# A change to a kernel

A Trainium2 kernel in raw Bass. Each change is traced through the code before it is run; then its result is given, and at the end why.

## The inputs

The reference program's inputs, by name, type and shape:

~~~text
x: float32 [64, 128, 256]
adj: int32 [64, 128, 128]
L0_gnn_attn_w: float32 [3, 512]
L0_gnn_attn_b: float32 [3]
L0_gnn_W1: float32 [3, 256, 1024]
L0_gnn_b1: float32 [3, 1024]
L0_gnn_W2: float32 [3, 1024, 256]
L0_gnn_b2: float32 [3, 256]
L0_gnn_g1: float32 [3, 256]
L0_gnn_beta1: float32 [3, 256]
L0_gnn_g2: float32 [3, 256]
L0_gnn_beta2: float32 [3, 256]
L1_gnn_W: float32 [256, 256]
L1_gnn_a: float32 [512, 1]
L2_gnn_weights: float32 [2, 256, 256]
L2_gnn_bias: float32 [16, 256]
L3_gnn_W: float32 [256, 256]
L3_gnn_b: float32 [256]
L3_gnn_attn: float32 [256, 256]
~~~

## The kernel

This version passes the check below. Parts that the changes do not touch are left out, as marked.

~~~python
import concourse.bass as bass
from concourse import mybir
from contextlib import ExitStack
F32, F16, BF16, I32 = mybir.dt.float32, mybir.dt.float16, mybir.dt.bfloat16, mybir.dt.int32
ALU, ACT, AX = mybir.AluOpType, mybir.ActivationFunctionType, mybir.AxisListType
B, N, D = 64, 128, 256
G = 4
NG = B // G
T = G * N
L = 3
KD = D // 128
H = 4 * D
KH = H // 128
STEPS = L * NG
EPS = 1e-5
SLOPE = 0.2
FAR = 9e15
WS = 64.0
HB = 3
PT_AT = 2
AGG_AT = 6
def first_network(nc, xs, ident, half, bank, x, adj, attn_w, attn_b, w1, b1_down, w2, b2, g1, beta1, g2, beta2, g1_down, beta1_down):
    ctx = ExitStack()
    with ctx:
        def sb(name, shape, dt=F32):
            return ctx.enter_context(nc.sbuf_tensor(name, shape, dt))
        def sem(name):
            return ctx.enter_context(nc.semaphore(name))
# ... lines 29 to 71 left out
        def pair(banks, g):
            return banks[g // 2][:, (g % 2) * D:(g % 2 + 1) * D]
        par_in = sem("par_in")
# ... lines 75 to 117 left out
        def _(eng):
            def load_w(l):
                eng.dma_start(stage[:, 0:2048].rearrange("p (k h) -> p k h", k=KD),
                              w1[l].rearrange("(k p) h -> p k h", p=128)).then_inc(w_in[0], 16)
                eng.dma_start(stage[:, 2048:4096].rearrange("p (k d) -> p k d", k=KH),
                              w2[l].rearrange("(k p) d -> p k d", p=128)).then_inc(w_in[1], 16)
            def load_adj(g, b):
                eng.dma_start(adji[:, b, :, :], adj[g].rearrange("g i j -> i g j")).then_inc(adj_in[b], 16)
            def load_x(g, b):
                eng.dma_start(xs[:, g, :, :], x[g].rearrange("g n d -> n g d")).then_inc(x_in[b], 16)
            load_w(0)
            load_adj(0, 0)
            load_adj(1, 1)
            load_x(0, 0)
            load_x(1, 1)
            for g in range(2, NG):
                eng.wait_ge(adj_used, g - 1)
                load_adj(g, g % 2)
            for l in range(1, L):
                eng.wait_ge(w_used, (KD + 1) * l)
                eng.wait_ge(w_split, (KD + 1) * l)
                eng.wait_ge(shift_ready, l)
                load_w(l)
            for g in range(NG):
                eng.wait_ge(x_in[g % 2], 16 * (g // 2 + 1))
                eng.sem_inc(x_ready, 1)
                if g + 2 < NG:
                    load_x(g + 2, g % 2)
            with eng.Fori(NG, STEPS) as s:
                eng.wait_ge(x_stored, s - (NG - 1))
                eng.sem_inc(x_ready, 1)
        @block.gpsimd
        def _(eng):
            eng.memset(ident[:, :], 0.0).then_inc(init_chain, 1)
            eng.memset(half[:, :], -0.5).then_inc(const_ready, 1)
            eng.wait_ge(init_chain, 1)
            eng.affine_select(out=ident[:, :], in_=ident[:, :], compare_op=ALU.not_equal, fill=1.0,
                              base=0, pattern=[[-1, 128]], channel_multiplier=1).then_inc(const_ready, 1)
            for tile, src in ((aw, attn_w), (g1b, g1), (betab, beta1), (junk_b2, b2), (g2b, g2), (beta2b, beta2)):
                eng.dma_start(tile[:, :, :], src.partition_broadcast(128)).then_inc(par_in, 16)
            eng.dma_start(ab[:, :], attn_b.partition_broadcast(128)).then_inc(par_in, 16)
            for tile, src in ((b1c, b1_down), (g1c, g1_down), (beta1c, beta1_down)):
                eng.dma_start(tile[:, :, :], src).then_inc(par_in, 16)
            eng.wait_ge(par_in, 16 * 10)
            eng.tensor_tensor(out=betab[:, :, :], in0=betab[:, :, :], in1=junk_b2[:, :, :], op=ALU.add)\
               .then_inc(hb_chain, 1)
            def wide(t, l):
                return t[:, l, :].unsqueeze(1).to_broadcast([128, G, D])
            def root(var_ready, rstd_ready, ve, rstd, s):
                eng.wait_ge(var_ready, s + 1)
                eng.tensor_tensor(out=rstd[:, :], in0=ve[:, :], in1=half[:, :], op=ALU.pow).then_inc(rstd_ready, 1)
            def gain1(s, l):
                eng.wait_ge(z_ready, s + 1)
                eng.tensor_tensor(out=hb[:, s & 1, :, :], in0=z[:, :, :], in1=wide(g1b, l), op=ALU.mult)\
                   .then_inc(hb_chain, 1)
                eng.wait_ge(hb_chain, s + 2)
                eng.tensor_tensor(out=hb[:, s & 1, :, :], in0=hb[:, s & 1, :, :], in1=wide(betab, l), op=ALU.add)\
                   .then_inc(hb_ready, 1)
            def gain2(s, slot, l):
                eng.wait_ge(z2_ready, s + 1)
                eng.tensor_tensor(out=xs[:, slot, :, :], in0=z2[:, :, :], in1=wide(g2b, l), op=ALU.mult)\
                   .then_inc(x_chain, 1)
                eng.wait_ge(x_chain, s + 1)
                eng.tensor_tensor(out=xs[:, slot, :, :], in0=xs[:, slot, :, :], in1=wide(beta2b, l), op=ALU.add)\
                   .then_inc(x_stored, 1)
            root(var1_ready, rstd1_ready, ve1, rstd1, 0)
            gain1(0, 0)
            def step(t, first=False, last=False):
                if not first:
                    u = t - 1
                    root(var2_ready, rstd2_ready, ve2, rstd2, u)
                    gain2(u, u & (NG - 1), layer(u))
                if not last:
                    s = t + 1
                    root(var1_ready, rstd1_ready, ve1, rstd1, s)
                    gain1(s, layer(s))
            step(0, first=True)
            with eng.Fori(1, STEPS - 1) as t:
                step(t)
            step(STEPS - 1, last=True)
            root(var2_ready, rstd2_ready, ve2, rstd2, STEPS - 1)
            gain2(STEPS - 1, NG - 1, L - 1)
# ... lines 200 to 210 left out
            def exps(s):
                eng.wait_ge(scores_ready, s + 1)
                for g in range(G):
                    ins = eng.activation(v[:, g, :], v[:, g, :], ACT.Exp, bias=nm[:, g:g + 1],
                                         accum_out=rs[:, g:g + 1])
                ins.then_inc(exp_done, 1)
# ... lines 217 to 253 left out
            def spread(s):
                eng.wait_ge(cols_done, 2 * G * (s + 1))
                for g in range(G):
                    ins = eng.matmul(sp[:, g * N:(g + 1) * N], sij[:, G + g:G + g + 1].to_broadcast([128, 128]),
                                     ident[:, :], start=True, stop=True)
                ins.then_inc(spread_ready, 1)
# ... lines 260 to 264 left out
            def gather(s, slot, first=False):
                eng.wait_ge(pt_copied, s + 1)
                eng.wait_ge(x_ready, s + 1)
                if not first:
                    eng.wait_ge(htl_done, KD * s)
                for g in range(G):
                    eng.matmul(pair(agg, g), pts[:, g, :], xs[:, slot, g, :], start=True, stop=True)\
                       .then_inc(agg_ready, 1)
# ... lines 273 to 321 left out
            def step(t, l, first=False, more=2):
                up(t, l, first, more)
                for g in range(G):
                    down(t, l, g, first)
                    if g == 1 and more >= 2:
                        spread(t + 2)
                    if g == G - 2 and more >= 1:
                        heads(t + 1)
# ... lines 330 to 399 left out
            def moments(zt, st, mv, ve, chain, base, var_ready):
                for g in range(G):
                    eng.wait_ge(chain, base + G + g)
                    eng.bn_stats(st[:, g, :], zt[:, g, :]).then_inc(chain, 1)
                    if g:
                        ins = eng.bn_aggr(mv[:, g - 1, :], st[:, g - 1, :])
                ins.then_inc(chain, 1)
                eng.wait_ge(chain, base + 2 * G + 1)
                eng.tensor_scalar(ve[:, 0:G - 1], mv[:, 0:G - 1, 1], EPS, None, ALU.add)
                eng.bn_aggr(mv[:, G - 1, :], st[:, G - 1, :]).then_inc(chain, 1)
                eng.wait_ge(chain, base + 2 * G + 2)
                eng.tensor_scalar(ve[:, G - 1:G], mv[:, G - 1:G, 1], EPS, None, ALU.add).then_inc(var_ready, 1)
# ... lines 412 to 468 left out
            def step(t, first=False, more=2):
                if not first:
                    residual2(t - 1, 1)
                    norm2(t - 1)
                gelu_low(t, 0)
                gelu_low(t, 1)
                if not first:
                    norm2_end(t - 1)
                for m in range(2, KH):
                    gelu_low(t, m)
                    if m >= KH - 1 - G and m < KH - 1 and more >= 2:
                        cols(t + 2, (t + 2) & (NG - 1), layer(t + 2), [m - (KH - 1 - G)])
                if more >= 1:
                    recip(t + 1)
                    gathered(t + 1, (t + 1) & (NG - 1))
                    norm1(t + 1)
                if more >= 2:
                    scores(t + 2, layer(t + 2))
                if more >= 1:
                    norm1_end(t + 1)
                if more >= 2:
                    scores_end(t + 2, (t + 2) & (NG - 1))
                if more >= 1:
                    head_low(t + 1)
                residual2(t, 0, first)
# ... lines 494 to 501 left out
def wait(eng, sem, value):
    if not isinstance(value, int) or value > 0:
        eng.wait_ge(sem, value)
def other_networks(nc, xs, ident, half, bank, x, adj, w1g, a1g, w2g, bias, w3, b3_down, b3, attn3, out):
    ctx = ExitStack()
    with ctx:
        def sb(name, shape, dt=F32):
            return ctx.enter_context(nc.sbuf_tensor(name, shape, dt))
        sems = {}
        def sem(name):
            sems[name] = ctx.enter_context(nc.semaphore(name))
            return sems[name]
        wf = sb("wf", [128, KD, D])
        ab2 = sb("ab2", [128, 2, D])
        wa = sb("wa", [128, KD, 2])
        wm2 = sb("wm2", [128, 2, KD, D])
        wm = sb("wm", [128, KD, D])
        biasm = sb("biasm", [128, D])
        wb = sb("wb", [128, KD, D])
        wat = sb("wat", [128, KD, D])
        bb = sb("bb", [128, D])
        bc = sb("bc", [128, KD])
        identb = sb("identb", [128, 128], BF16)
        pick = sb("pick", [128, 4, 32], BF16)
        xin = sb("xin", [128, 2, G, D])
        adji = sb("adji2", [128, 2, G, N], I32)
        lab = sb("lab", [128, 4, G, N], BF16)
        r1 = sb("r1", [128, G, D])
        u1 = sb("u1", [128, G, D])
        u1t = sb("u1t", [128, KD, T])
        wh = sb("wh", [128, G, D])
        ec = sb("ec", [128, 2 * G])
# ... lines 534 to 542 left out
        negf = sb("negf", [128, G, D])
        posf = sb("posf", [128, G, D])
        r2 = sb("r2", [128, G, D])
        u2 = sb("u2", [128, G, D])
        u2t = sb("u2t", [128, KD, T])
        labt = sb("labt", [128, T], BF16)
        hot = sb("hot", [128, 16, T], BF16)
        cnt = sb("cnt", [128, T])
        r3 = sb("r3", [128, G, D])
        u3 = sb("u3", [128, G, D])
        u3t = sb("u3t", [128, KD, T])
        hh = sb("hh", [128, G, D])
        hht = sb("hht", [128, KD, T])
        hat = sb("hat", [128, KD, T])
# ... lines 557 to 561 left out
        ptb = sb("ptb", [128, G, N])
        negb = sb("negb", [128, G, D])
        posb = sb("posb", [128, G, D])
        y = sb("y", [128, G, D])
        class Norm:
            def __init__(self, name):
                self.st = sb(name + "_st", [128, G, 6])
                self.mv = sb(name + "_mv", [128, G, 2])
# ... lines 570 to 579 left out
        n1, n2, n3, n4 = Norm("n1"), Norm("n2"), Norm("n3"), Norm("n4")
        fp, fs = bank[0:2], bank[2]
        mp = bank[3:5]
        bp, bs = bank[5:7], bank[7]
        def pair(banks, g):
            return banks[g // 2][:, (g % 2) * D:(g % 2 + 1) * D]
        def flat(t):
            return t[:, :, :].rearrange("p a b -> p (a b)")
        def half_of(t, i):
            return t[:, 2 * i:2 * i + 2, :].rearrange("p g d -> p (g d)")
        par_in = sem("par2_in")
# ... lines 591 to 598 left out
        u1_turned, u1t_done = sem("u1_turned"), sem("u1t_done")
# ... lines 600 to 610 left out
        fneg, fpos, fexpn = sem("fneg"), sem("fpos"), sem("fexpn")
        fsum = sem("fsum")
        u2_raw = sem("u2_raw")
        lab_turned, labt_done = sem("lab_turned"), sem("labt_done")
        hot_ready = sem("hot_ready")
        cnt_ready, cnt_done = sem("cnt_ready"), sem("cnt_done")
        u2_turned, u2t_done = sem("u2_turned"), sem("u2t_done")
        mout = sem("mout")
        r3_ready = sem("r3_ready")
        u3_turned, u3t_done = sem("u3_turned"), sem("u3t_done")
        hht_ready, hht_done = sem("hht_ready"), sem("hht_done")
        hat_ready, hat_done = sem("hat_ready"), sem("hat_done")
        hh_ready, hh_done = sem("hh_ready"), sem("hh_done")
# ... lines 624 to 628 left out
        bturn, bturn_done = sem("bturn"), sem("bturn_done")
        bagg = sem("bagg")
        bneg, bpos, bexpn = sem("bneg"), sem("bpos"), sem("bexpn")
        bsum = sem("bsum")
        y_raw = sem("y_raw")
        out_done = sem("out_done")
        block = ctx.enter_context(nc.Block())
        def steps(eng, step):
            for i in range(-3, 1):
                step(i)
            with eng.Fori(1, NG - 3) as i:
                step(i)
            for i in range(NG - 3, NG + 1):
                step(i)
        def there(s):
            return not isinstance(s, int) or 0 <= s < NG
        @block.sync
        def _(eng):
            for dst, src in (
                (wf[:, :, :], w1g.rearrange("(k p) o -> p k o", p=128)),
                (ab2[:, :, :], a1g.partition_broadcast(128)),
                (wm2[:, :, :, :].rearrange("p w k o -> p (w k) o"), w2g.rearrange("(w k p) o -> p (w k) o", p=128, k=KD)),
                (wb[:, :, :], w3.rearrange("(k p) o -> p k o", p=128)),
                (wat[:, :, :], attn3.rearrange("(k p) o -> p k o", p=128)),
                (bb[:, :], b3.partition_broadcast(128)),
                (bc[:, :], b3_down),
            ):
                eng.dma_start(dst, src).then_inc(par_in, 16)
            eng.wait_ge(const_ready, 1)
            for c in range(4):
                eng.dma_start(biasm[32 * c:32 * c + 4, :], bias[c]).then_inc(par_in, 16)
            def load(s, b):
                eng.dma_start(adji[:, b, :, :], adj[s].rearrange("g i j -> i g j")).then_inc(adj_in[b], 16)
                eng.dma_start(xin[:, b, :, :], x[s].rearrange("g n d -> n g d")).then_inc(x_in[b], 16)
            def store(s):
                eng.wait_ge(n4.done, s + 1)
                eng.dma_start(out[s].rearrange("g n d -> n g d"), y[:, :, :]).then_inc(out_done, 16)
            load(0, 0)
            load(1, 1)
            for s in range(2, 6):
                eng.wait_ge(lab_ready, s - 1)
                eng.wait_ge(r1_ready, s - 1)
                load(s, s % 2)
            with eng.Fori(0, (NG - 6) // 2) as h:
                for b in range(2):
                    eng.wait_ge(lab_ready, 2 * h + 5 + b)
                    eng.wait_ge(r1_ready, 2 * h + 5 + b)
                    load(2 * h + 6 + b, b)
                    store(2 * h + b)
            for s in range(NG - 6, NG):
                store(s)
            eng.wait_ge(out_done, 16 * NG)
        @block.gpsimd
        def _(eng):
            eng.memset(biasm[:, :], 0.0).then_inc(const_ready, 1)
            eng.memset(pick[:, :, :], 0.0).then_inc(pick_chain, 1)
            eng.tensor_copy(identb[:, :], ident[:, :]).then_inc(const_ready, 1)
            eng.wait_ge(pick_chain, 1)
            eng.affine_select(out=pick[:, :, :], in_=pick[:, :, :], compare_op=ALU.not_equal, fill=1.0,
                              base=0, pattern=[[1, 4], [-1, 32]], channel_multiplier=0).then_inc(const_ready, 1)
            def root(n, s, shift=False):
                if there(s):
                    eng.wait_ge(n.var_ready, s + 1)
                    eng.tensor_tensor(out=n.rstd[:, :], in0=n.ve[:, :], in1=half[:, :], op=ALU.pow)\
                       .then_inc(n.rstd_ready, 1)
                    if shift:
                        eng.tensor_scalar(n.drop[:, :], n.mv[:, :, 0], -1.0, None, ALU.mult)\
                           .then_inc(n.drop_ready, 1)
                        eng.wait_ge(n.rstd_ready, s + 1)
                        eng.wait_ge(n.drop_ready, s + 1)
                        eng.tensor_tensor(out=n.shift[:, :], in0=n.drop[:, :], in1=n.rstd[:, :], op=ALU.mult)\
                           .then_inc(n.shift_ready, 1)
            def enter(s, b):
                if there(s):
                    eng.wait_ge(adj_in[b], 16 * (s // 2 + 1) if isinstance(s, int) else ((s >> 1) + 1) * 16)
                    wait(eng, n1.done, s)
                    wait(eng, bscores, s - 3)
                    eng.tensor_copy(lab[:, s & 3, :, :], adji[:, b, :, :]).then_inc(lab_ready, 1)
                    eng.wait_ge(x_in[b], 16 * (s // 2 + 1) if isinstance(s, int) else ((s >> 1) + 1) * 16)
                    eng.tensor_tensor(out=r1[:, :, :], in0=xin[:, b, :, :], in1=xs[:, s, :, :], op=ALU.add)\
                       .then_inc(r1_ready, 1)
            def add_pos(s, total, total_ready, pos, pos_ready, raw):
                if there(s):
                    eng.wait_ge(total_ready, s + 1)
                    eng.wait_ge(pos_ready, s + 1)
                    eng.tensor_tensor(out=total[:, :, :], in0=total[:, :, :], in1=pos[:, :, :], op=ALU.add)\
                       .then_inc(raw, 1)
            def step(i, b):
                add_pos(i - 1, y, bsum, posb, bpos, y_raw)
                root(n2, i + 1)
                enter(i + 3, b)
                root(n1, i + 3, shift=True)
                root(n4, i - 1, shift=True)
                add_pos(i + 2, r2, fsum, posf, fpos, u2_raw)
                root(n3, i + 1)
            for i in range(-3, 1):
                step(i, (i + 3) % 2)
            with eng.Fori(0, (NG - 4) // 2) as h:
                step(2 * h + 1, 0)
                step(2 * h + 2, 1)
            for i in range(NG - 3, NG + 1):
                step(i, 0)
        @block.scalar
        def _(eng):
            eng.wait_ge(par_in, 16 * 11)
            def banks_out(s, banks, ready, dst, done, bias_col=None):
                if there(s):
                    for k in range(2):
                        eng.wait_ge(ready, 2 * s + k + 1)
                        if bias_col is None:
                            eng.activation(dst(k), banks[k][:, :], ACT.Copy).then_inc(done, 1)
                        else:
                            eng.activation(dst(k), banks[k][:, :], ACT.Identity, bias=bias_col[:, k:k + 1])\
                               .then_inc(done, 1)
            def one_out(s, src, ready, dst, done):
                if there(s):
                    eng.wait_ge(ready, s + 1)
                    eng.activation(dst, src, ACT.Copy).then_inc(done, 1)
            def exps(s, vt, nm, rs, scores_ready, done):
                if there(s):
                    eng.wait_ge(scores_ready, s + 1)
                    for g in range(G):
                        ins = eng.activation(vt[:, g, :], vt[:, g, :], ACT.Exp, bias=nm[:, g:g + 1],
                                             accum_out=rs[:, g:g + 1])
                    ins.then_inc(done, 1)
            def elu(s, banks, agg_ready, ri, ri_ready, pos, pos_ready, neg, neg_ready, expn, raw):
                if there(s):
                    eng.wait_ge(ri_ready, s + 1)
                    wait(eng, raw, s)
                    for g in range(G):
                        eng.wait_ge(agg_ready, G * s + g // 2 * 2 + 2)
                        eng.wait_ge(neg_ready, 2 * s + g // 2 + 1)
                        ins = eng.activation(pos[:, g, :], pair(banks, g), ACT.Relu, scale=ri[:, g:g + 1])
                    ins.then_inc(pos_ready, 1)
                    eng.activation(flat(neg), flat(neg), ACT.Exp).then_inc(expn, 1)
            def normed(s, n, src, dst, readers):
                if there(s):
                    eng.wait_ge(n.shift_ready, s + 1)
                    for reader, count in readers:
                        wait(eng, reader, count)
                    for g in range(G):
                        ins = eng.activation(dst[:, g, :], src[:, g, :], ACT.Identity, scale=n.rstd[:, g:g + 1],
                                             bias=n.shift[:, g:g + 1])
                    ins.then_inc(n.done, 1)
            def step(i):
                banks_out(i + 2, fp, u1_turned, lambda k: u1t[:, k, :], u1t_done)
                elu(i - 1, bp, bagg, rib, bri, posb, bpos, negb, bneg, bexpn, y_raw)
                one_out(i + 1, mp[0][:, :].bitcast(BF16)[:, 0:T], lab_turned, labt[:, :], labt_done)
                banks_out(i + 2, fp, wh_ready, lambda k: half_of(wh, k), wh_done)
                one_out(i + 2, fs[:, 0:2 * G], ec_ready, ec[:, :], ec_done)
                banks_out(i, bp, u3_turned, lambda k: u3t[:, k, :], u3t_done)
                exps(i + 2, vf, nmf, rsf, fscores, fexp)
                banks_out(i, bp, hht_ready, lambda k: hht[:, k, :], hht_done, bc)
                one_out(i + 1, mp[1][:, :], cnt_ready, cnt[:, :], cnt_done)
                banks_out(i + 1, mp, u2_turned, lambda k: u2t[:, k, :], u2t_done)
                banks_out(i, bp, hat_ready, lambda k: hat[:, k, :], hat_done)
                normed(i - 1, n4, y, y, [])
                one_out(i + 2, fs[:, :], fturn, flat(ptf), fturn_done)
                exps(i, vb, nmb, rsb, bscores, bexp)
                elu(i + 2, fp, fagg, rif, fri, posf, fpos, negf, fneg, fexpn, u2_raw)
                normed(i + 3, n1, r1, u1, [(fsum, i + 3), (u1_turned, 2 * (i + 3))])
                one_out(i, bs[:, :], bturn, flat(ptb), bturn_done)
            steps(eng, step)
        @block.tensor
        def _(eng):
            eng.wait_ge(par_in, 16 * 11)
            eng.wait_ge(const_ready, 3)
            eng.wait_ge(wa_ready, 5)
            def turn_features(s, src, src_ready, banks, turned, bank_free, free_count):
                if there(s):
                    eng.wait_ge(src_ready, s + 1)
                    wait(eng, bank_free, free_count)
                    for k in range(KD):
                        for g in range(G):
                            ins = eng.transpose(banks[k][:, g * N:(g + 1) * N], src[:, g, k * 128:(k + 1) * 128],
                                                ident[:, :])
                        ins.then_inc(turned, 1)
            def turn_probs(s, src, src_ready, bank_, turned):
                if there(s):
                    eng.wait_ge(src_ready, s + 1)
                    for g in range(G):
                        ins = eng.transpose(bank_[:, g * N:(g + 1) * N], src[:, g, :], ident[:, :])
                    ins.then_inc(turned, 1)
            def turn_labels(s):
                if there(s):
                    eng.wait_ge(lab_ready, s + 1)
                    wait(eng, r3_ready, 2 * s)
                    for g in range(G):
                        ins = eng.transpose(mp[0][:, :].bitcast(BF16)[:, g * N:(g + 1) * N],
                                            lab[:, s & 3, g, :], identb[:, :])
                    ins.then_inc(lab_turned, 1)
            def project(s):
                if there(s):
# ... lines 822 to 825 left out
                                             start=(k == 0), stop=(k == KD - 1))
                        if g % 2:
                            ins.then_inc(wh_ready, 1)
                    wait(eng, fturn_done, s)
                    for g in range(G):
                        for k in range(KD):
                            ins = eng.matmul(fs[:, 2 * g:2 * g + 2], u1t[:, k, g * N:(g + 1) * N], wa[:, k, :],
                                             start=(k == 0), stop=(k == KD - 1))
                    ins.then_inc(ec_ready, 1)
            def spread(s):
                if there(s):
                    eng.wait_ge(ec_done, s + 1)
                    for g in range(G):
                        ins = eng.matmul(fs[:, g * N:(g + 1) * N],
                                         ec[:, 2 * g + 1:2 * g + 2].to_broadcast([128, 128]), ident[:, :],
                                         start=True, stop=True)
                    ins.then_inc(fspread, 1)
            def gather(s, pt, pt_done, feats, feats_done, feats_count, banks, ready):
                if there(s):
                    eng.wait_ge(pt_done, s + 1)
                    eng.wait_ge(feats_done, feats_count)
                    for g in range(G):
                        eng.matmul(pair(banks, g), pt[:, g, :], feats[:, g, :], start=True, stop=True)\
                           .then_inc(ready, 1)
            def count(s):
                if there(s):
                    for q in range(4):
                        eng.wait_ge(hot_ready, 4 * s + q + 1)
                        for c in range(4):
                            ins = eng.matmul(mp[1][32 * c:32 * c + 32, :], pick[:, q, :], hot[:, 4 * q + c, :],
                                             start=(q == 0), stop=(q == 3), tile_position=(0, 32 * c))
                    ins.then_inc(cnt_ready, 1)
            def mid(s):
                if there(s):
                    eng.wait_ge(u2t_done, 2 * s + 2)
                    eng.wait_ge(cnt_done, s + 1)
                    for g in range(G):
                        for k in range(KD):
                            eng.matmul(pair(mp, g), u2t[:, k, g * N:(g + 1) * N], wm[:, k, :],
                                       start=(k == 0), stop=False)
                        ins = eng.matmul(pair(mp, g), cnt[:, g * N:(g + 1) * N], biasm[:, :], start=False, stop=True)
                        if g % 2:
                            ins.then_inc(mout, 1)
            def across(s, w, src, src_done, done):
                if there(s):
                    eng.wait_ge(src_done, 2 * s + 2)
                    for o in range(KD):
                        for k in range(KD):
                            ins = eng.matmul(bp[o][:, :], w[:, k, o * 128:(o + 1) * 128], src[:, k, :],
                                             start=(k == 0), stop=(k == KD - 1))
                        ins.then_inc(done, 1)
            def along(s):
                if there(s):
                    eng.wait_ge(hat_done, 2 * s + 2)
                    for g in range(G):
                        for k in range(KD):
                            ins = eng.matmul(pair(bp, g), u3t[:, k, g * N:(g + 1) * N], wb[:, k, :],
                                             start=(k == 0), stop=(k == KD - 1))
                        if g % 2:
                            ins.then_inc(hh_ready, 1)
            def back_scores(s):
                if there(s):
                    wait(eng, bturn_done, s)
                    for g in range(G):
                        for k in range(KD):
                            ins = eng.matmul(bs[:, g * N:(g + 1) * N], hat[:, k, g * N:(g + 1) * N],
                                             hht[:, k, g * N:(g + 1) * N], start=(k == 0), stop=(k == KD - 1))
                    ins.then_inc(bsc, 1)
            def step(i):
                f, m, b = i + 2, i + 1, i
                turn_features(f, u1, n1.done, fp, u1_turned, fpos, f)
                turn_labels(m)
                project(f)
                turn_features(b, u3, n3.done, bp, u3_turned, bpos, b)
                spread(f)
                across(b, wb, u3t, u3t_done, hht_ready)
                count(m)
                if there(m):
                    eng.wait_ge(labt_done, m + 1)
                    eng.wait_ge(cnt_done, m + 1)
                turn_features(m, u2, n2.done, mp, u2_turned, r3_ready, 2 * m)
                across(b, wat, hht, hht_done, hat_ready)
                along(b)
                back_scores(b)
                turn_probs(f, vf, ftop, fs, fturn)
                gather(f, ptf, fturn_done, wh, wh_done, 2 * f + 2, fp, fagg)
                mid(m)
                turn_probs(b, vb, bexp, bs, bturn)
                gather(b, ptb, bturn_done, hh, hh_done, 2 * b + 2, bp, bagg)
            steps(eng, step)
        @block.vector
        def _(eng):
            eng.wait_ge(par_in, 16 * 11)
            eng.tensor_tensor(out=flat(wm), in0=wm2[:, 0, :, :].rearrange("p k o -> p (k o)"),
                              in1=wm2[:, 1, :, :].rearrange("p k o -> p (k o)"), op=ALU.add).then_inc(wa_ready, 1)
            for k in range(KD):
                for a in range(2):
# ... lines 923 to 925 left out
            eng.wait_ge(wa_ready, 5)
            def moments(s, n, src, ready):
                if there(s):
                    eng.wait_ge(ready, s + 1)
                    base = (G + 2) * s
                    for g in range(G):
                        if g:
                            eng.wait_ge(n.chain, base + g)
                        eng.bn_stats(n.st[:, g, :], src[:, g, :]).then_inc(n.chain, 1)
                        if g:
                            ins = eng.bn_aggr(n.mv[:, g - 1, :], n.st[:, g - 1, :])
                    ins.then_inc(n.chain, 1)
                    eng.wait_ge(n.chain, base + G + 1)
                    eng.tensor_scalar(n.ve[:, 0:G - 1], n.mv[:, 0:G - 1, 1], EPS, None, ALU.add)
                    eng.bn_aggr(n.mv[:, G - 1, :], n.st[:, G - 1, :]).then_inc(n.chain, 1)
                    eng.wait_ge(n.chain, base + G + 2)
                    eng.tensor_scalar(n.ve[:, G - 1:G], n.mv[:, G - 1:G, 1], EPS, None, ALU.add)\
                       .then_inc(n.var_ready, 1)
            def normed(s, n, src, dst, readers=()):
                if there(s):
                    eng.wait_ge(n.rstd_ready, s + 1)
                    for reader, count in readers:
                        wait(eng, reader, count)
                    for g in range(G):
                        ins = eng.tensor_scalar(dst[:, g, :], src[:, g, :], n.mv[:, g, 0:1], n.rstd[:, g:g + 1],
                                                ALU.subtract, ALU.mult)
                    ins.then_inc(n.done, 1)
            def hots(s):
                if there(s):
                    eng.wait_ge(labt_done, s + 1)
                    wait(eng, cnt_ready, s)
                    for l in range(16):
                        ins = eng.tensor_scalar(hot[:, l, :], labt[:, :], float(l), None, ALU.is_equal)
                        if l % 4 == 3:
                            ins.then_inc(hot_ready, 1)
# ... lines 961 to 999 left out
            def negatives(s, banks, agg_ready, ri, ri_ready, neg, neg_ready):
                if there(s):
                    eng.wait_ge(ri_ready, s + 1)
                    for g in range(G):
                        eng.wait_ge(agg_ready, G * s + g // 2 * 2 + 2)
                        ins = eng.tensor_scalar(neg[:, g, :], pair(banks, g), ri[:, g:g + 1], 0.0, ALU.mult, ALU.min)
                        if g % 2:
                            ins.then_inc(neg_ready, 1)
            def less_one(s, neg, expn, base, dst, sum_ready, readers=()):
                if there(s):
                    eng.wait_ge(expn, s + 1)
                    for reader, count in readers:
                        wait(eng, reader, count)
                    eng.scalar_tensor_tensor(out=flat(dst), in0=flat(neg), scalar=-1.0, in1=flat(base),
                                             op0=ALU.add, op1=ALU.add).then_inc(sum_ready, 1)
            def mid_sum(s):
                if there(s):
                    for k in range(2):
                        eng.wait_ge(mout, 2 * s + k + 1)
                        eng.scalar_tensor_tensor(out=half_of(r3, k), in0=half_of(u2, k), scalar=2.0,
                                                 in1=mp[k][:, :], op0=ALU.mult, op1=ALU.add).then_inc(r3_ready, 1)
            def add_bias(s):
                if there(s):
                    for k in range(2):
                        eng.wait_ge(hh_ready, 2 * s + k + 1)
                        eng.tensor_tensor(out=hh[:, 2 * k:2 * k + 2, :],
                                          in0=bp[k][:, :].rearrange("p (g d) -> p g d", g=2),
                                          in1=bb[:, :].unsqueeze(1).to_broadcast([128, 2, D]), op=ALU.add)\
                           .then_inc(hh_done, 1)
            def back_softmax(s):
                if there(s):
                    eng.tensor_scalar(mkb[:, :, :], lab[:, s & 3, :, :], 0.0, -3e38, ALU.is_equal, ALU.mult)\
                       .then_inc(bchain, 1)
                    eng.wait_ge(bchain, 2 * s + 1)
                    wait(eng, bturn, s)
                    eng.wait_ge(bsc, s + 1)
                    eng.tensor_tensor(out=vb[:, :, :], in0=mkb[:, :, :],
                                      in1=bs[:, :].rearrange("p (g n) -> p g n", g=G), op=ALU.add).then_inc(bchain, 1)
                    eng.wait_ge(bchain, 2 * s + 2)
                    eng.tensor_reduce(nmb[:, :], vb[:, :, :], AX.X, ALU.max, negate=True).then_inc(bscores, 1)
            def back_recip(s):
                if there(s):
                    eng.wait_ge(bexp, s + 1)
                    eng.reciprocal(rib[:, :], rsb[:, :]).then_inc(bri, 1)
            def step(i):
                f, m, b = i + 2, i + 1, i
                negatives(b - 1, bp, bagg, rib, bri, negb, bneg)
                less_one(b - 1, negb, bexpn, u3, y, bsum, [(out_done, 16 * (b - 1))])
                normed(b, n3, r3, u3, [(bsum, b), (u3_turned, 2 * b)])
                moments(m, n2, r2, u2_raw)
                front_scores(f)
                normed(m, n2, r2, u2, [(u2_turned, 2 * m)])
                hots(m)
                largest(f)
                moments(f + 1, n1, r1, r1_ready)
                moments(b - 1, n4, y, y_raw)
                add_bias(b)
                back_softmax(b)
                negatives(f, fp, fagg, rif, fri, negf, fneg)
                back_recip(b)
                less_one(f, negf, fexpn, u1, r2, fsum)
                if there(m):
                    mid_sum(m)
                    eng.wait_ge(r3_ready, 2 * m + 2)
                moments(m, n3, r3, n2.done)
            steps(eng, step)
def layer(s):
    return s // NG if isinstance(s, int) else (s >> (NG.bit_length() - 1)).with_bounds(min_val=0, max_val=L - 1)
# ... lines 1068 to 1070 left out
def build(nc, x, adj, first, others, out):
    with (
        nc.sbuf_tensor("xs", [128, NG, G, D], F32) as xs,
        nc.sbuf_tensor("ident", [128, 128], F32) as ident,
        nc.sbuf_tensor("half", [128, G], F32) as half,
        ExitStack() as ctx,
    ):
        bank = [ctx.enter_context(nc.psum_tensor(f"bank{i}", [128, T], F32)) for i in range(8)]
        first_network(nc, xs, ident, half, bank, x, adj, *first)
        other_networks(nc, xs, ident, half, bank, x, adj, *others, out)
def kernel(**inputs):
# ... lines 1082 to 1086 left out
    def give(name, shape=None, order=None, as_name=None):
        a = np.asarray(inputs[name])
        if shape:
            a = a.reshape(shape)
        if order:
            a = a.transpose(order)
        name = "in_" + (as_name or name)
        arrays[name] = np.ascontiguousarray(a)
        return nc.dram_tensor(name, a.shape, mybir.dt.from_np(a.dtype), kind="ExternalInput").ap()
# ... lines 1096 to 1098 left out
    adj = give("adj", (NG, G, N, N))
# ... lines 1100 to 1102 left out
    others = [give("L1_gnn_W"), give("L1_gnn_a", (2, D)),
              give("L2_gnn_weights", (2, D, D), (0, 2, 1)).rearrange("w i o -> (w i) o"),
              give("L2_gnn_bias", (4, 4, D), (1, 0, 2)),
              give("L3_gnn_W", None, (1, 0)), give("L3_gnn_b", (KD, 128), (1, 0), "b3_down"), give("L3_gnn_b"),
              give("L3_gnn_attn")]
    out = nc.dram_tensor("out", (NG, G, N, D), F32, kind="ExternalOutput").ap()
    build(nc, x, adj, first, others, out)
# ... lines 1110 to 1112 left out
~~~

## The check

Each version is built for the chip and then run in the instruction-level simulator with its race detector on. The run must end, and the outputs must be finite and agree with the reference within bounds. A version can fail by a data race, a semaphore race, a deadlock, NaN or inf, wrong values, a read of memory that it has not written, or a refusal by the build. The simulator fills memory that was never written with NaN and refuses most reads of bytes that still belong to an earlier tile.

## Change 1, to the kernel above

~~~diff
--- before.py
+++ after.py
@@ -502,7 +502,7 @@
 def wait(eng, sem, value):
     if not isinstance(value, int) or value > 0:
         eng.wait_ge(sem, value)
-def other_networks(nc, xs, ident, half, bank, x, adj, w1g, a1g, w2g, bias, w3, b3_down, b3, attn3, out):
+def other_networks(nc, xs, ident, half, bank, x, adj, w1g, a1g, w2g, bias, w3, b3_down, attn3, out):
     ctx = ExitStack()
     with ctx:
         def sb(name, shape, dt=F32):
@@ -512,14 +512,11 @@
             sems[name] = ctx.enter_context(nc.semaphore(name))
             return sems[name]
         wf = sb("wf", [128, KD, D])
-        ab2 = sb("ab2", [128, 2, D])
         wa = sb("wa", [128, KD, 2])
-        wm2 = sb("wm2", [128, 2, KD, D])
         wm = sb("wm", [128, KD, D])
         biasm = sb("biasm", [128, D])
         wb = sb("wb", [128, KD, D])
         wat = sb("wat", [128, KD, D])
-        bb = sb("bb", [128, D])
         bc = sb("bc", [128, KD])
         identb = sb("identb", [128, 128], BF16)
         pick = sb("pick", [128, 4, 32], BF16)
@@ -527,7 +524,7 @@
         adji = sb("adji2", [128, 2, G, N], I32)
         lab = sb("lab", [128, 4, G, N], BF16)
         r1 = sb("r1", [128, G, D])
-        u1 = sb("u1", [128, G, D])
+        u1 = [sb(f"u1_{i}", [128, G, D]) for i in range(2)]
         u1t = sb("u1t", [128, KD, T])
         wh = sb("wh", [128, G, D])
         ec = sb("ec", [128, 2 * G])
@@ -549,7 +546,7 @@
         hot = sb("hot", [128, 16, T], BF16)
         cnt = sb("cnt", [128, T])
         r3 = sb("r3", [128, G, D])
-        u3 = sb("u3", [128, G, D])
+        u3 = [sb(f"u3_{i}", [128, G, D]) for i in range(2)]
         u3t = sb("u3t", [128, KD, T])
         hh = sb("hh", [128, G, D])
         hht = sb("hht", [128, KD, T])
@@ -563,6 +560,8 @@
         negb = sb("negb", [128, G, D])
         posb = sb("posb", [128, G, D])
         y = sb("y", [128, G, D])
+        wm2 = y[:, :, :].rearrange("p (w k) o -> p w k o", k=KD)
+        ab2 = negb[:, 0:2, :]
         class Norm:
             def __init__(self, name):
                 self.st = sb(name + "_st", [128, G, 6])
@@ -634,12 +633,13 @@
         out_done = sem("out_done")
         block = ctx.enter_context(nc.Block())
         def steps(eng, step):
-            for i in range(-3, 1):
-                step(i)
-            with eng.Fori(1, NG - 3) as i:
-                step(i)
+            for i in range(-3, 3):
+                step(i, i % 2)
+            with eng.Fori(0, (NG - 6) // 2) as h:
+                step(2 * h + 3, 1)
+                step(2 * h + 4, 0)
             for i in range(NG - 3, NG + 1):
-                step(i)
+                step(i, i % 2)
         def there(s):
             return not isinstance(s, int) or 0 <= s < NG
         @block.sync
@@ -647,10 +647,9 @@
             for dst, src in (
                 (wf[:, :, :], w1g.rearrange("(k p) o -> p k o", p=128)),
                 (ab2[:, :, :], a1g.partition_broadcast(128)),
-                (wm2[:, :, :, :].rearrange("p w k o -> p (w k) o"), w2g.rearrange("(w k p) o -> p (w k) o", p=128, k=KD)),
+                (y[:, :, :], w2g.rearrange("(w k p) o -> p (w k) o", p=128, k=KD)),
                 (wb[:, :, :], w3.rearrange("(k p) o -> p k o", p=128)),
                 (wat[:, :, :], attn3.rearrange("(k p) o -> p k o", p=128)),
-                (bb[:, :], b3.partition_broadcast(128)),
                 (bc[:, :], b3_down),
             ):
                 eng.dma_start(dst, src).then_inc(par_in, 16)
@@ -713,24 +712,18 @@
                     eng.wait_ge(pos_ready, s + 1)
                     eng.tensor_tensor(out=total[:, :, :], in0=total[:, :, :], in1=pos[:, :, :], op=ALU.add)\
                        .then_inc(raw, 1)
-            def step(i, b):
+            def step(i, own):
+                root(n3, i)
                 add_pos(i - 1, y, bsum, posb, bpos, y_raw)
                 root(n2, i + 1)
-                enter(i + 3, b)
+                enter(i + 3, 1 - own)
                 root(n1, i + 3, shift=True)
                 root(n4, i - 1, shift=True)
                 add_pos(i + 2, r2, fsum, posf, fpos, u2_raw)
-                root(n3, i + 1)
-            for i in range(-3, 1):
-                step(i, (i + 3) % 2)
-            with eng.Fori(0, (NG - 4) // 2) as h:
-                step(2 * h + 1, 0)
-                step(2 * h + 2, 1)
-            for i in range(NG - 3, NG + 1):
-                step(i, 0)
+            steps(eng, step)
         @block.scalar
         def _(eng):
-            eng.wait_ge(par_in, 16 * 11)
+            eng.wait_ge(par_in, 16 * 10)
             def banks_out(s, banks, ready, dst, done, bias_col=None):
                 if there(s):
                     for k in range(2):
@@ -770,28 +763,29 @@
                         ins = eng.activation(dst[:, g, :], src[:, g, :], ACT.Identity, scale=n.rstd[:, g:g + 1],
                                              bias=n.shift[:, g:g + 1])
                     ins.then_inc(n.done, 1)
-            def step(i):
+            def step(i, own):
                 banks_out(i + 2, fp, u1_turned, lambda k: u1t[:, k, :], u1t_done)
+                one_out(i + 1, mp[0][:, :].bitcast(BF16)[:, 0:T], lab_turned, labt[:, :], labt_done)
                 elu(i - 1, bp, bagg, rib, bri, posb, bpos, negb, bneg, bexpn, y_raw)
-                one_out(i + 1, mp[0][:, :].bitcast(BF16)[:, 0:T], lab_turned, labt[:, :], labt_done)
                 banks_out(i + 2, fp, wh_ready, lambda k: half_of(wh, k), wh_done)
+                banks_out(i, bp, u3_turned, lambda k: u3t[:, k, :], u3t_done)
                 one_out(i + 2, fs[:, 0:2 * G], ec_ready, ec[:, :], ec_done)
-                banks_out(i, bp, u3_turned, lambda k: u3t[:, k, :], u3t_done)
+                banks_out(i, bp, hht_ready, lambda k: hht[:, k, :], hht_done, bc)
                 exps(i + 2, vf, nmf, rsf, fscores, fexp)
-                banks_out(i, bp, hht_ready, lambda k: hht[:, k, :], hht_done, bc)
                 one_out(i + 1, mp[1][:, :], cnt_ready, cnt[:, :], cnt_done)
+                banks_out(i, bp, hat_ready, lambda k: hat[:, k, :], hat_done)
                 banks_out(i + 1, mp, u2_turned, lambda k: u2t[:, k, :], u2t_done)
-                banks_out(i, bp, hat_ready, lambda k: hat[:, k, :], hat_done)
-                normed(i - 1, n4, y, y, [])
                 one_out(i + 2, fs[:, :], fturn, flat(ptf), fturn_done)
+                banks_out(i, bp, hh_ready, lambda k: half_of(hh, k), hh_done)
                 exps(i, vb, nmb, rsb, bscores, bexp)
                 elu(i + 2, fp, fagg, rif, fri, posf, fpos, negf, fneg, fexpn, u2_raw)
-                normed(i + 3, n1, r1, u1, [(fsum, i + 3), (u1_turned, 2 * (i + 3))])
                 one_out(i, bs[:, :], bturn, flat(ptb), bturn_done)
+                normed(i + 3, n1, r1, u1[1 - own], [(fsum, i + 2), (u1_turned, 2 * (i + 2))])
+                normed(i - 1, n4, y, y, [])
             steps(eng, step)
         @block.tensor
         def _(eng):
-            eng.wait_ge(par_in, 16 * 11)
+            eng.wait_ge(par_in, 16 * 10)
             eng.wait_ge(const_ready, 3)
             eng.wait_ge(wa_ready, 5)
             def turn_features(s, src, src_ready, banks, turned, bank_free, free_count):
@@ -826,6 +820,8 @@
                                              start=(k == 0), stop=(k == KD - 1))
                         if g % 2:
                             ins.then_inc(wh_ready, 1)
+            def score_columns(s):
+                if there(s):
                     wait(eng, fturn_done, s)
                     for g in range(G):
                         for k in range(KD):
@@ -855,32 +851,31 @@
                             ins = eng.matmul(mp[1][32 * c:32 * c + 32, :], pick[:, q, :], hot[:, 4 * q + c, :],
                                              start=(q == 0), stop=(q == 3), tile_position=(0, 32 * c))
                     ins.then_inc(cnt_ready, 1)
-            def mid(s):
+            def mid(s, a):
                 if there(s):
                     eng.wait_ge(u2t_done, 2 * s + 2)
                     eng.wait_ge(cnt_done, s + 1)
-                    for g in range(G):
+                    for g in (2 * a, 2 * a + 1):
                         for k in range(KD):
                             eng.matmul(pair(mp, g), u2t[:, k, g * N:(g + 1) * N], wm[:, k, :],
                                        start=(k == 0), stop=False)
                         ins = eng.matmul(pair(mp, g), cnt[:, g * N:(g + 1) * N], biasm[:, :], start=False, stop=True)
                         if g % 2:
                             ins.then_inc(mout, 1)
-            def across(s, w, src, src_done, done):
+            def across(s, o, w, src, src_done, done):
                 if there(s):
                     eng.wait_ge(src_done, 2 * s + 2)
-                    for o in range(KD):
+                    for k in range(KD):
+                        ins = eng.matmul(bp[o][:, :], w[:, k, o * 128:(o + 1) * 128], src[:, k, :],
+                                         start=(k == 0), stop=(k == KD - 1))
+                    ins.then_inc(done, 1)
+            def turn_back(s):
+                if there(s):
+                    eng.wait_ge(hat_done, 2 * s + 2)
+                    for g in range(G):
                         for k in range(KD):
-                            ins = eng.matmul(bp[o][:, :], w[:, k, o * 128:(o + 1) * 128], src[:, k, :],
-                                             start=(k == 0), stop=(k == KD - 1))
-                        ins.then_inc(done, 1)
-            def along(s):
-                if there(s):
-                    eng.wait_ge(hat_done, 2 * s + 2)
-                    for g in range(G):
-                        for k in range(KD):
-                            ins = eng.matmul(pair(bp, g), u3t[:, k, g * N:(g + 1) * N], wb[:, k, :],
-                                             start=(k == 0), stop=(k == KD - 1))
+                            ins = eng.transpose(pair(bp, g)[:, k * 128:(k + 1) * 128], hht[:, k, g * N:(g + 1) * N],
+                                                ident[:, :])
                         if g % 2:
                             ins.then_inc(hh_ready, 1)
             def back_scores(s):
@@ -891,31 +886,35 @@
                             ins = eng.matmul(bs[:, g * N:(g + 1) * N], hat[:, k, g * N:(g + 1) * N],
                                              hht[:, k, g * N:(g + 1) * N], start=(k == 0), stop=(k == KD - 1))
                     ins.then_inc(bsc, 1)
-            def step(i):
+            def step(i, own):
                 f, m, b = i + 2, i + 1, i
-                turn_features(f, u1, n1.done, fp, u1_turned, fpos, f)
+                turn_features(f, u1[own], n1.done, fp, u1_turned, fpos, f)
+                gather(b - 1, ptb, bturn_done, hh, hh_done, 2 * b, bp, bagg)
                 turn_labels(m)
                 project(f)
-                turn_features(b, u3, n3.done, bp, u3_turned, bpos, b)
+                turn_features(b, u3[own], n3.done, bp, u3_turned, bpos, b)
+                score_columns(f)
+                across(b, 0, wb, u3t, u3t_done, hht_ready)
                 spread(f)
-                across(b, wb, u3t, u3t_done, hht_ready)
+                across(b, 1, wb, u3t, u3t_done, hht_ready)
                 count(m)
+                across(b, 0, wat, hht, hht_done, hat_ready)
+                across(b, 1, wat, hht, hht_done, hat_ready)
                 if there(m):
                     eng.wait_ge(labt_done, m + 1)
                     eng.wait_ge(cnt_done, m + 1)
                 turn_features(m, u2, n2.done, mp, u2_turned, r3_ready, 2 * m)
-                across(b, wat, hht, hht_done, hat_ready)
-                along(b)
                 back_scores(b)
                 turn_probs(f, vf, ftop, fs, fturn)
+                turn_back(b)
                 gather(f, ptf, fturn_done, wh, wh_done, 2 * f + 2, fp, fagg)
-                mid(m)
+                mid(m, 0)
                 turn_probs(b, vb, bexp, bs, bturn)
-                gather(b, ptb, bturn_done, hh, hh_done, 2 * b + 2, bp, bagg)
+                mid(m, 1)
             steps(eng, step)
         @block.vector
         def _(eng):
-            eng.wait_ge(par_in, 16 * 11)
+            eng.wait_ge(par_in, 16 * 10)
             eng.tensor_tensor(out=flat(wm), in0=wm2[:, 0, :, :].rearrange("p k o -> p (k o)"),
                               in1=wm2[:, 1, :, :].rearrange("p k o -> p (k o)"), op=ALU.add).then_inc(wa_ready, 1)
             for k in range(KD):
@@ -1018,14 +1017,6 @@
                         eng.wait_ge(mout, 2 * s + k + 1)
                         eng.scalar_tensor_tensor(out=half_of(r3, k), in0=half_of(u2, k), scalar=2.0,
                                                  in1=mp[k][:, :], op0=ALU.mult, op1=ALU.add).then_inc(r3_ready, 1)
-            def add_bias(s):
-                if there(s):
-                    for k in range(2):
-                        eng.wait_ge(hh_ready, 2 * s + k + 1)
-                        eng.tensor_tensor(out=hh[:, 2 * k:2 * k + 2, :],
-                                          in0=bp[k][:, :].rearrange("p (g d) -> p g d", g=2),
-                                          in1=bb[:, :].unsqueeze(1).to_broadcast([128, 2, D]), op=ALU.add)\
-                           .then_inc(hh_done, 1)
             def back_softmax(s):
                 if there(s):
                     eng.tensor_scalar(mkb[:, :, :], lab[:, s & 3, :, :], 0.0, -3e38, ALU.is_equal, ALU.mult)\
@@ -1041,27 +1032,26 @@
                 if there(s):
                     eng.wait_ge(bexp, s + 1)
                     eng.reciprocal(rib[:, :], rsb[:, :]).then_inc(bri, 1)
-            def step(i):
+            def step(i, own):
                 f, m, b = i + 2, i + 1, i
+                if there(b):
+                    eng.wait_ge(r3_ready, 2 * b + 2)
+                moments(b, n3, r3, n2.done)
                 negatives(b - 1, bp, bagg, rib, bri, negb, bneg)
-                less_one(b - 1, negb, bexpn, u3, y, bsum, [(out_done, 16 * (b - 1))])
-                normed(b, n3, r3, u3, [(bsum, b), (u3_turned, 2 * b)])
+                normed(b, n3, r3, u3[own], [(bsum, b - 1), (u3_turned, 2 * b - 2)])
+                less_one(b - 1, negb, bexpn, u3[1 - own], y, bsum, [(out_done, 16 * (b - 1))])
+                hots(m)
                 moments(m, n2, r2, u2_raw)
                 front_scores(f)
-                normed(m, n2, r2, u2, [(u2_turned, 2 * m)])
-                hots(m)
+                normed(m, n2, r2, u2, [(r3_ready, 2 * m), (u2_turned, 2 * m)])
                 largest(f)
+                back_softmax(b)
                 moments(f + 1, n1, r1, r1_ready)
-                moments(b - 1, n4, y, y_raw)
-                add_bias(b)
-                back_softmax(b)
                 negatives(f, fp, fagg, rif, fri, negf, fneg)
                 back_recip(b)
-                less_one(f, negf, fexpn, u1, r2, fsum)
-                if there(m):
-                    mid_sum(m)
-                    eng.wait_ge(r3_ready, 2 * m + 2)
-                moments(m, n3, r3, n2.done)
+                less_one(f, negf, fexpn, u1[own], r2, fsum, [(n2.done, f)])
+                moments(b - 1, n4, y, y_raw)
+                mid_sum(m)
             steps(eng, step)
 def layer(s):
     return s // NG if isinstance(s, int) else (s >> (NG.bit_length() - 1)).with_bounds(min_val=0, max_val=L - 1)
@@ -1103,7 +1093,7 @@
     others = [give("L1_gnn_W"), give("L1_gnn_a", (2, D)),
               give("L2_gnn_weights", (2, D, D), (0, 2, 1)).rearrange("w i o -> (w i) o"),
               give("L2_gnn_bias", (4, 4, D), (1, 0, 2)),
-              give("L3_gnn_W", None, (1, 0)), give("L3_gnn_b", (KD, 128), (1, 0), "b3_down"), give("L3_gnn_b"),
+              give("L3_gnn_W", None, (1, 0)), give("L3_gnn_b", (KD, 128), (1, 0), "b3_down"),
               give("L3_gnn_attn")]
     out = nc.dram_tensor("out", (NG, G, N, D), F32, kind="ExternalOutput").ap()
     build(nc, x, adj, first, others, out)
~~~

### Trace

1. Hunks, in order.
- `other_networks` drops `b3`, `bb`, and the separate `ab2` and `wm2`. It views `wm2` in `y` and `ab2` in `negb`. `u1` and `u3` become lists of two.
- `steps` passes `own` and unrolls by two. The sync engine loads one tensor fewer, so the `par_in` waits go from 11 to 10.
- gpsimd: `root(n3, i)` now leads the step, and `enter` uses buffer `1 - own`.
- scalar: reordered. It gains a copy `bp` -> `hh` on `hh_ready`/`hh_done`. `normed` n1 waits for `fsum, i + 2` and `u1_turned, 2 * (i + 2)`.
- tensor: `score_columns` is split from `project`, `mid` and `across` are split by bank, and `along` becomes `turn_back`. The `bp` gather moves into the next step, and `back_scores` now precedes `turn_back`.
- vector: `add_bias` goes, `moments` n3 moves to the next step, and `less_one`, `normed`, `hots` and `mid_sum` are reordered with new counts.
- `kernel` gives one input fewer.

2. Step coverage. NG = 64/4 = 16. The static trips are -3..2. Fori has h = 0..4 and gives `2 * h + 3` and `2 * h + 4`, so 3..12. The tail is 13..16. Every step runs once, and `own` equals i mod 2 throughout (3 -> 1, 4 -> 0, 12 -> 0). `enter(i + 3, 1 - own)` at i = -3 has own 1, so buffer 0, matching `load(0, 0)`. At i = 12 it is s = 15, buffer 1. This closes.

3. Setup. The DMA count is 6 + 4 = 10, matching `16 * 10`. `y` is [128, 4, 256], viewed as w = 2, k = 2. Vector reads `wm2` and waits for `wa_ready` at 5 before any step. `y` is first rewritten by `less_one(0)` in step 1 and `negb` by `negatives(0)` in step 1, both on vector. The reads of `ab2` are in left-out lines 923 to 925, so they are not judged; `wa_ready` reaching 5 follows them.

4. Does `u1` with two buffers need the old counts? At i = 5, scalar writes s = 8 into u1[0], last used by s = 6. `fsum` >= 7 means `less_one(6)` is done, and `u1_turned` >= 14 means features 6 are turned. For `u3` at b = 5, `bsum` >= 4 covers `less_one(3)` and `u3_turned` >= 8 covers turn 3. The parities agree (`u3[1 - own]` for b-1). Closed.

5. Can n3 statistics come late? `moments(b, n3, ...)` follows a wait for `r3_ready` at 2b+2, which `mid_sum(b)` supplies at the end of step b-1. `root(n3, i)` is first on gpsimd in the step, so `normed(b, n3, ...)` is served. `less_one(f)` rewrites `r2` after `n2.done` >= f, which is `normed(m)` with m = f-1. `normed` n2 waits for `r3_ready` at 2m, so `mid_sum(m-1)` has read `u2`. Closed.

6. Banks `bp` in step 5. `gather(4)` waits for `hh_done` >= 10 and `bturn_done` >= 5, so the scalar copies of both banks are over. `turn_features(5)` waits for `bpos` >= 5, and `elu` waits for `neg_ready` before its reads, so scalar and vector do not meet there. `across(.., wb)` waits for `u3t_done` at 12, `across(.., wat)` for `hht_done` at 12, and `turn_back` for `hat_done` at 12. `hh_ready` is incremented at g = 1, with the other bank still to be written, and at g = 3, when both are. Values: `hht` holds W3 u3 plus `bc`, and its 128x128 blocks transpose to rows n, columns k*128, which is `hh` with bias. All of this is legal fp32 into PSUM.

7. Banks `mp`. `turn_labels(m)` waits for `r3_ready` 2m, so both banks are free for labels and count. `turn_features(m)` waits for `labt_done` and `cnt_done`. `mid(m, 0)` fills mp[0] and `mid(m, 1)` fills mp[1], while `mid_sum` reads only the signalled bank. Closed.

8. Removed block: `along(s)` carried `eng.wait_ge(hat_done, 2 * s + 2)` and stood before `back_scores(s)`. `back_scores` itself has only `wait(eng, bturn_done, s)`, yet it reads `hat[:, k, ...]` and `hht[:, k, ...]`. In the new order the same `hat_done` wait sits in `turn_back(b)`, issued after `back_scores(b)`. Is `hat` covered by anything between? For `hht`, `across(b, 0, wat, ...)` waits for `hht_done` 2b+2, so that operand is ordered. For `hat`, the waits that follow `across(b, 1, wat, ...)` are examined one by one:
- `labt_done` m+1: the scalar copy comes near the start of the step, before the `hat` copies.
- `cnt_done` m+1: scalar issues `one_out(... cnt_done)` immediately before `banks_out(i, bp, hat_ready, ...)`, so it covers neither `hat` copy.
- `n2.done` m+1: vector `normed(m)`, fed by gpsimd `root(n2)`. In the printed lines its predecessors need scalar's `elu(b-1)`, nothing after the `hat` copies of b.
- `r3_ready` 2m belongs to the previous step.
- `bturn_done` b is the copy of probabilities b-1, one step earlier.

None implies `hat_done` 2b+2.

9. Hand run, i = 15: m = 16 and f = 17 are absent, so `turn_features(m)` and both waits of `if there(m)` vanish. Tensor issues `across(15, 1, wat, ...)`, whose completion makes `hat_ready` 32, then goes straight to `back_scores(15)` with `bturn_done` >= 15, long since met. Scalar is only then allowed to copy bp[1] to hat[:, 1]. Tensor reads hat[:, 1] beside that write and would take block 14's values. At i = 0, the wait for `n2.done` at 2 probably delays the tensor engine past the copy, so the bytes may be right, but no semaphore orders write and read. The Trainium skill's architecture overview states that engines run independently and synchronize only through semaphores, so being slower in time is no order.

10. Could the write be ordered after the read, at least? `hat` copies for b wait for `hat_ready` 2b+1, which precedes the read in tensor order. So write and read are free against each other in every step.

11. Remaining places. `ptb` is rewritten after `bturn` b+1, which follows `gather(b-1)` on tensor. `hh` is rewritten after `hh_ready`, also after that gather. `lab` slot s&3 is guarded by `bscores` s-3. The scalar sequence ec copy, then hht copies, matches tensor's `spread` between the two `across` calls, so no cycle appears there. The left-out `front_scores` and the start of `project` are not judged.

12. Weighing. The unordered read of `hat` by `back_scores` against scalar's `banks_out(..., hat_done)` exists on every schedule and should be met at step 0 by the race detector. Wrong values in step 15, or a refused read of an unwritten `hat` in step 0, would be consequences ranked behind it. The forecast is a data race in SBUF on `hat`.

Verdict before the run: it fails with a data race (chance of passing: 4 in 100).

### Result

The version failed with a data race.

~~~text
RaceCondition: Single-core race (core 0)
READ(hat) without proper synchronization with prior op WRITE(hat) which is Activation instruction #1175, but this READ is only synchronized with Activation instructions through #1174.
Prior Instruction I-2906 : ACT Activation wait:S[hat_ready]>=1 out=[dt.float32@hat_set:[[1024, 128], [1, 512]]] in=[dt.float32@bank5_set:[[512, 128], [1, 512]], 0, 1, 0] func=ActivationFunctionType.Copy  update:S[hat_done]++1
Current Instruction I-3816 :  PE Matmult out=[dt.float32@bank7_set:[[512, 128], [1, 128]]] in=[dt.float32@hht_set:[[1024, 128], [1, 128]], dt.float32@hat_set:[[1024, 128], [1, 128]]] start_tensor_calc=True stop_tensor_calc=False tile_size=(128, 128) tile_position=(0, 0) 
~~~

## Trying a fix

Step 8 found this. The message pairs scalar's block-0 write of `hat` (wait `hat_ready`>=1) with the `bank7` matmul of `back_scores`; activation #1175 is that write, #1174 the last one ordered. A `hat_done` wait of `2 * s + 2` must precede those matmuls, covering both halves.

~~~diff
--- before.py
+++ after.py
@@ -881,4 +881,5 @@
             def back_scores(s):
                 if there(s):
+                    eng.wait_ge(hat_done, 2 * s + 2)
                     wait(eng, bturn_done, s)
                     for g in range(G):
~~~

Two `hat` copies per block make `2 * s + 2` exact, and both precede anything on scalar that needs `back_scores(s)`. Tensor has already issued both `across(.., wat)` calls, `spread` and `count`, which feed scalar up to those copies, so no cycle appears. The new order of `bp`, `hh`, `ptb`, `u1` and `u3` holds on a recount. The left-out lines of `front_scores` and `project` could still hide a second race. Chance of passing: 82 in 100.

The patched version passed the check.

The pass confirms that the added `hat_done` wait closes the race and that the count `2 * s + 2` causes no deadlock in the simulator; the patched version was not run on a chip. It cures the fault and keeps all of the change. The same wait in `turn_back` is now redundant, and no other printed place needs mending. The forecast's doubt about `front_scores` and `project` rested on left-out lines; the check met no second race there.

## Why change 1 failed

Before the change, `along(b)` stood before `back_scores(b)` on the tensor engine, and its `hat_done` wait protected both. The deciding rule is in the Trainium skill's architecture overview: engines run in parallel and are ordered only by semaphores. A chip is exposed too: at i = 15 the `if there(m)` waits vanish, and tensor can read `hat` before scalar writes it (not run).

The trace in hindsight. The forecast was right. Step 8 decided it: it followed the `hat_done` wait out with `along`, and found that the nearest scalar event tensor waits for is the `cnt_done` copy immediately before the `hat` copies. Step 10 ruled out the other direction, and step 12 placed the report at step 0, as the message does.

The patched version differs from the failing one by the added wait alone, so in the simulator its pass settles the doubts about `u1`, `u3`, `bp`, `mp` and a cycle, and about the lines that steps 3 and 11 left unjudged. The stale values in step 9 remain not run.

To carry over. When a block that carries a semaphore wait is replaced or moved below another block on the same engine, list what the blocks after its old place read and write, and check that each of these accesses is still ordered, by a wait of its own or through a chain of waits, after every earlier access of another engine that it must follow.
